# A change to a kernel

A Trainium2 kernel in raw Bass. Each change is traced through the code before it is run; then its result is given, and at the end why.

## The inputs

From the reference program:

~~~python
kernel_name = 'mk_sandwich_d1_jaxref_r2_320b6b'
_drawn_inputs = setup_inputs
def setup_inputs(seed: int=0):
    np.random.seed(seed)
    _w = jnp.asarray
    def _L0_attn_setup():
        import jax, jax.numpy as jnp
        import numpy as np
        D_MODEL = 512
        NUM_HEADS = 16
        HEAD_DIM = D_MODEL // NUM_HEADS
        ALPHA = 1.0
        key = jax.random.key(seed)
        ks = jax.random.split(key, 9)
        B, T, D = (2, 1024, D_MODEL)
        s = 1.0 / np.sqrt(D)
        inp = {'x': jax.random.normal(ks[0], (B, T, D), dtype=jnp.float32), 'Wq': jax.random.uniform(ks[1], (D, D), jnp.float32, -s, s), 'bq': jax.random.uniform(ks[2], (D,), jnp.float32, -s, s), 'Wk': jax.random.uniform(ks[3], (D, D), jnp.float32, -s, s), 'bk': jax.random.uniform(ks[4], (D,), jnp.float32, -s, s), 'Wv': jax.random.uniform(ks[5], (D, D), jnp.float32, -s, s), 'bv': jax.random.uniform(ks[6], (D,), jnp.float32, -s, s), 'Wo': jax.random.uniform(ks[7], (D, D), jnp.float32, -s, s), 'bo': jax.random.uniform(ks[8], (D,), jnp.float32, -s, s)}
        return inp
    _L0_attn_in = _L0_attn_setup()
    def _L0_ffn_setup():
        import jax, jax.numpy as jnp
        import numpy as np
        IN_FEATURES = 512
        ACT_BITS = 4
        def _hadamard(size: int) -> np.ndarray:
            h = np.array([[1.0]], dtype=np.float64)
            while h.shape[0] < size:
                h = np.block([[h, h], [h, -h]])
            return (h / np.sqrt(size)).astype(np.float32)
        def _quantize_activations(x, bits=ACT_BITS):
            pos = 2 ** (bits - 1) - 1
            neg = 2 ** (bits - 1)
            scale = jnp.clip(jnp.max(jnp.abs(jax.lax.stop_gradient(x)), axis=-1, keepdims=True), 1e-05) / pos
            q = jnp.clip(jnp.round(x / scale), -neg, pos) * scale
            return x + jax.lax.stop_gradient(q - x)
        def _ternary_quantize_ste(w):
            scale = jnp.clip(jnp.mean(jnp.abs(jax.lax.stop_gradient(w)), axis=1, keepdims=True), 1e-05)
            n = w / scale
            tern = jnp.where(n > 0.5, 1.0, jnp.where(n < -0.5, -1.0, 0.0))
            q = tern * scale
            return w + jax.lax.stop_gradient(q - w)
        key = jax.random.key(seed)
        k1, k2 = jax.random.split(key)
        x = jax.random.normal(k1, (8, 4096, IN_FEATURES), dtype=jnp.float32)
        bound = 1.0 / np.sqrt(IN_FEATURES)
        weight = jax.random.uniform(k2, (512, IN_FEATURES), dtype=jnp.float32, minval=-bound, maxval=bound)
        return {'x': x, 'weight': weight}
    _L0_ffn_in = _L0_ffn_setup()
    _d = {'L0_attn_x': _L0_attn_in['x'], 'L0_attn_Wq': _L0_attn_in['Wq'], 'L0_attn_bq': _L0_attn_in['bq'], 'L0_attn_Wk': _L0_attn_in['Wk'], 'L0_attn_bk': _L0_attn_in['bk'], 'L0_attn_Wv': _L0_attn_in['Wv'], 'L0_attn_bv': _L0_attn_in['bv'], 'L0_attn_Wo': _L0_attn_in['Wo'], 'L0_attn_bo': _L0_attn_in['bo'], 'L0_ffn_weight': _L0_ffn_in['weight']}
    _x0 = _d['L0_attn_x']
    _d['L0_attn_x'] = jax.random.normal(jax.random.fold_in(jax.random.key(seed), 1), (8, 1024, 512), dtype=_x0.dtype)
    del _x0
    return _d
def setup_inputs(seed=0):
    import zlib
    import numpy as np
    out = dict(_drawn_inputs(seed))
    spreads = {}
    factors = {}
    for name, (base, spread) in spreads.items():
        noise = np.random.default_rng([zlib.crc32(name.encode()), seed]).standard_normal(out[name].shape)
        drawn = base * np.exp(spread * noise) if base else spread * noise
        out[name] = jnp.asarray(drawn.astype(out[name].dtype))
    for name, factor in factors.items():
        out[name] = (out[name] * factor).astype(out[name].dtype)
    return out
~~~

## The kernel

This version passes the check below. Parts that the changes do not touch are left out, as marked.

~~~python
from contextlib import ExitStack
import concourse.bass as bass
from concourse import mybir
P = 128
B, T, D = 8, 1024, 512
NH, HD = 16, 32
TT = T // P
KC = D // P
HALF = T // 2
EPS = 1e-5
QMAX = 7.0
ROUND = 1.5 * 2.0 ** 23
SCALE = float(HD) ** -0.5
HAD = float(D) ** -0.5
LOW = -3.0e38
PRIME = 1
SX, SW = 2.0 ** 4, 2.0 ** 6
SQ = SX * SW
SS = SQ * SQ
RP = 3 * HD
# ... lines 21 to 25 left out
TP = 2
W2 = TP * P
# ... lines 28 to 34 stand in the diff
BACKW = 24
BW = BACKW + SUB
# ... lines 37 to 42 left out
AX_X = mybir.AxisListType.X
AX_XY = mybir.AxisListType.XY
def until(eng, sem, value):
    if value > 0:
        eng.wait_ge(sem, value)
def fast_path(nc, x, wqT, wkT, wvT, woT, bq, bk, bv, bo, wff, had16, identity, window, ident16,
              rows_const, headsel, out, flag_sb):
    with ExitStack() as ctx:
        def sb(name, shape, dt):
            return ctx.enter_context(nc.sbuf_tensor("f_" + name, shape, dt))
        def sem(name):
            return ctx.enter_context(nc.semaphore("f_" + name))
        def ps(name):
            return ctx.enter_context(nc.psum_tensor("f_" + name, [P, D], F32))
        ps_st = [ps("st0"), ps("st1")]
        ps_o = [ps("o0"), ps("o1")]
        ps_job = [ps(f"job{i}") for i in range(4)]
        def bank(kind, i=0):
            return ps_job[ORDER.index((kind, i)) % 4]
        W = {n: (sb(f"w{n}h", [P, KC, D], F16), sb(f"w{n}l", [P, KC, D], F16)) for n in "qkvo"}
        had = sb("had", [P, KC, D], F16)
        ternT = sb("ternT", [P, KC, D], BF16)
        xT = [(sb(f"xTh{i}", [P, KC, W2], F16), sb(f"xTl{i}", [P, KC, W2], F16)) for i in range(2)]
        OT = [(sb(f"OTh{i}", [P, KC, W2], F16), sb(f"OTl{i}", [P, KC, W2], F16)) for i in range(2)]
        stacks = [sb(f"stacks{i}", [P, 2, NH, W2], F16) for i in range(3)]
# ... lines 68 to 72 left out
        ident = sb("ident", [P, P], F32)
        identh = sb("identh", [P, P], F16)
        identb = sb("identb", [P, P], BF16)
        window_sb = sb("window", [P, 7 * BW], BF16)
        sel = sb("sel", [P, 4, P], BF16)
        ones = sb("ones", [P, HD], F32)
        bo_bc = sb("bo_bc", [P, D], F32)
        ffscale_bc = sb("ffscale_bc", [P, D], F32)
        bias = sb("bias", [P, 3, KC], F32)
# ... lines 82 to 96 left out
        guard = sb("guard", [P, 16], F32)
# ... lines 98 to 101 left out
        f_veps, f_rstd = col(4), col(6)
# ... lines 103 to 109 left out
        ffcol = small[:, 46:62].rearrange("p (a c) -> p a c", c=KC)
        minus_half = sb("minus_half", [P, TP], F32)
        round_col = sb("round_col", [P, 1], F32)
        fst = sb("fst", [P, TP, 6], F32)
# ... lines 114 to 124 stand in the diff
        xTh_made = sem("xTh_made")
        xTl_made = sem("xTl_made")
        f_veps_made = sem("f_veps_made")
        f_rstd_made = sem("f_rstd_made")
# ... lines 129 to 180 left out
        out_done = sem("out_done")
        guard_step = sem("guard_step")
        guard_spread = sem("guard_spread")
        wide = [t[:].bitcast(F32).rearrange("p m h n -> p (m h n)").rearrange("p (a c n) -> p a c n", a=2, n=D)
                for t in stacks]
        wstage = [wide[i // 2][:, i % 2] for i in range(4)]
        ffstage, fftmp = wide[2][:, 0], wide[2][:, 1]
# ... lines 188 to 197 stand in the diff
            return t[s // PER, s % PER * W2:(s % PER + 1) * W2, :].rearrange("(t p) n -> p t n", p=P)
        def parts(s):
            return ([(s, 0, 0, P, 2 * P)] + ([(s - 1, 1, 0, 0, P)] if s % PER else [])
                    + [(s, 1, 1, 3 * P, P)])
        @block.sync
        def _(sp):
# ... lines 204 to 226 stand in the diff
                for part, which in enumerate(((0, 2), (0, 3), (1, 2))):
                    pair = slice(which[0], which[1] + 1, which[1] - which[0])
                    for r in range(4):
                        sp.dma_start(stacks[n % 3][part * HD:(part + 1) * HD, :, 4 * r:4 * r + 4, :],
                                     stage[r * HD:(r + 1) * HD, pair, :, :]).then_inc(stacked, 16)
            def max_rows(s):
                sp.wait_ge(max_kept, s + 1)
                for part in range(2):
# ... lines 235 to 241 stand in the diff
                    until(sp, x1_made, TP * (s - 1))
                    sp.dma_start(xres[:], rows_of(x, s - 1)).then_inc(xres_in, 16)
                if has(s + 3) and s + 3 >= 2:
# ... lines 245 to 250 stand in the diff
            nc.gpsimd.memset(minus_half[:], -0.5).then_inc(pool_consts, 1)
# ... lines 252 to 258 stand in the diff
            def clear_future(s, g):
                pool.wait_ge(expd, NH * s + 4 * g + 4)
# ... lines 261 to 270 left out
            def finish_out(k):
                for t in range(TP):
                    pool.wait_ge(z_normed, TP * k + t + 1)
                    nc.gpsimd.tensor_tensor(z[:, t, :], z[:, t, :], x1[k % 2][:, t, :],
# ... lines 275 to 281 stand in the diff
                if has(n):
                    square_of(n, 0)
# ... lines 284 to 297 left out
                if has(k):
                    power(x_rstd, x_veps, x_veps_made, k + 1, x_rstd_made)
                if has(s):
                    clear_future(s, 3)
# ... lines 302 to 325 stand in the diff
                                     bank("x", t)[:].rearrange("p (c n) -> p c n", c=KC), ACT.Copy,
                                     scale=SX).then_inc(xTh_made, 1)
# ... lines 328 to 333 stand in the diff
                    nc.scalar.activation(stage[:, 2 * m, g, :], bank("qk", g)[:, m * W2:(m + 1) * W2], ACT.Identity,
                                         bias=bias[:, m, g:g + 1]).then_inc(qk_high, 1)
            def keep_v(n, t):
                act.wait_ge(v_product, TP * n + t + 1)
                until(act, pv_done, 4 * (n - 1))
                nc.scalar.activation(V[n % 3][:, t, :], bank("v", t)[:], ACT.Copy, scale=1.0 / SQ).then_inc(v_kept, 1)
            def keep_max(s):
                act.wait_ge(max_turned, s + 1)
                until(act, max_in, s * 32)
                nc.scalar.activation(mrow[:], bank("max")[0:4 * NH, 0:P // 2].bitcast(F16),
                                     ACT.Copy).then_inc(max_kept, 1)
            def exps(s, g, half):
                lo = 0 if s % PER else P
                for r in (2 * half, 2 * half + 1):
# ... lines 348 to 350 left out
                    nc.scalar.activation(PT[g % 2][:, r, lo:D], ps_st[r % 2][:, lo:D], ACT.Exp,
                                         scale=1.0 / SS).then_inc(expd, 1)
            def heads_high(s, g):
                act.wait_ge(o32_made, 4 * s + g + 1)
                nc.scalar.activation(OT[s % 2][0][:, g, :], o32[:, g % 2, :],
                                     ACT.Identity, bias=bias[:, 2, g:g + 1]).then_inc(OTh_made, 1)
            def x2_high(k, t):
                act.wait_ge(x2_turned, TP * k + t + 1)
                until(act, h_product, TP * k + t - 1)
                nc.scalar.activation(x2T[0][:, :, t * P:(t + 1) * P],
                                     bank("turn", t)[:].rearrange("p (c n) -> p c n", c=KC), ACT.Copy,
                                     scale=SX).then_inc(x2h_made, 1)
            def round_levels(k, t):
                act.wait_ge(qinv_made, TP * k + t + 1)
                nc.scalar.activation(y[:, t, :], bank("h", t)[:], ACT.Identity, bias=round_col[:],
                                     scale=qinv[:, t:t + 1]).then_inc(rounded, 1)
            def keep_q(k, t):
                act.wait_ge(q_turned, TP * k + t + 1)
                until(act, f_product, TP * k + t - 1)
                nc.scalar.activation(qT[:, :, t * P:(t + 1) * P],
                                     bank("q", t)[:, 0:D // 2].bitcast(BF16).rearrange("p (c n) -> p c n", c=KC),
                                     ACT.Copy).then_inc(qT_made, 1)
            def norm_z(k):
                act.wait_ge(z_cols, k + 1)
# ... lines 375 to 384 stand in the diff
                    keep_q(k - 1, 0)
                if has(n):
                    qk_high_part(n, 1)
                if has(k - 1):
# ... lines 389 to 400 stand in the diff
                if has(k - 1):
                    norm_z(k - 1)
# ... lines 403 to 409 left out
                if has(s):
# ... lines 411 to 416 stand in the diff
                    x2_high(k, 0)
# ... lines 418 to 427 left out
                if has(m):
                    front_high(m, 1)
                if has(k):
# ... lines 431 to 471 stand in the diff
            def note(ins):
                bsteps[0] += 1
                ins.then_inc(back_step, 1)
            def settled():
                dve.wait_ge(back_step, bsteps[0])
            def front_stats(m):
                dve.wait_ge(xin_in[m % 2], (m // 2 + 1) * 16)
                for t in range(TP):
                    fnote(nc.vector.bn_stats(fst[:, t, :], xin[m % 2][:, t, :]))
                until(dve, xn_made, TP * m)
                dve.wait_ge(front_step, fsteps[0])
                for t in range(TP):
                    fnote(nc.vector.bn_aggr(f_mv[:, t, :], fst[:, t, :]))
                dve.wait_ge(front_step, fsteps[0])
                nc.vector.tensor_scalar(f_veps, f_mv[:, :, 1], EPS, None, ALU.add).then_inc(f_veps_made, 1)
            def front_norm(m):
                dve.wait_ge(f_rstd_made, m + 1)
                for t in range(TP):
                    nc.vector.tensor_scalar(xin[m % 2][:, t, :], xin[m % 2][:, t, :], f_mv[:, t, 0:1],
                                            f_rstd[:, t:t + 1], ALU.subtract, ALU.mult).then_inc(xn_made, 1)
            def front_low(m, t):
                dve.wait_ge(xTh_made, TP * m + t + 1)
                cols = slice(t * P, (t + 1) * P)
                nc.vector.scalar_tensor_tensor(xT[m % 2][1][:, :, cols],
                                               bank("x", t)[:].rearrange("p (c n) -> p c n", c=KC), SX,
                                               xT[m % 2][0][:, :, cols], ALU.mult, ALU.subtract)\
                  .then_inc(xTl_made, 1)
            def qk_low_part(n, g):
# ... lines 500 to 502 left out
                for m in range(2):
                    nc.vector.scalar_tensor_tensor(stage[:, 2 * m + 1, g, :], bank("qk", g)[:, m * W2:(m + 1) * W2],
                                                   bias[:, m, g:g + 1], stage[:, 2 * m, g, :], ALU.add,
                                                   ALU.subtract).then_inc(qk_low, 1)
            def keep_norms(n):
                dve.wait_ge(norms_product, n + 1)
                nc.vector.tensor_reduce(nmax[:, n:n + 1], bank("norms")[:], AX_X, ALU.max).then_inc(norms_kept, 1)
            def maxima(n, i):
# ... lines 511 to 513 left out
                nc.vector.tensor_reduce(rmax[:, n % 2, 4 * i:4 * i + 4],
                                        bank("s", i)[:, 0:4 * BW].rearrange("q (i k) -> q i k", k=BW),
                                        AX_X, ALU.max).then_inc(max_found, 1)
            def split_max(n):
                dve.wait_ge(max_found, 8 * n + 8)
                nc.vector.tensor_reduce(mmin[:, n:n + 1], rmax[:, n % 2, :], AX_X, ALU.min).then_inc(min_found, 1)
# ... lines 520 to 526 left out
            def normalise(s, g):
                dve.wait_ge(pv_done, 4 * s + g + 1)
                until(dve, OTl_made, 4 * s + g - 1)
                nc.vector.reciprocal(o32[:, g % 2, :], ps_o[g % 2][:, W2:D]).then_inc(recip_made, 1)
# ... lines 531 to 538 left out
            def statistics(which, src, mv):
                for t in range(TP):
                    note(nc.vector.bn_stats(bst[:, which, t, :], src[:, t, :]))
                settled()
                for t in range(TP):
                    note(nc.vector.bn_aggr(mv[:, t, :], bst[:, which, t, :]))
# ... lines 545 to 550 stand in the diff
                dve.wait_ge(y_made, TP * k + TP)
# ... lines 552 to 564 left out
            def x2_norm(k):
                dve.wait_ge(x_rstd_made, k + 1)
                for t in range(TP):
                    nc.vector.tensor_scalar(y[:, t, :], x1[k % 2][:, t, :], x_mv[:, t, 0:1], x_rstd[:, t:t + 1],
                                            ALU.subtract, ALU.mult).then_inc(x2_made, 1)
            def x2_low(k, t):
                dve.wait_ge(x2h_made, TP * k + t + 1)
                nc.vector.scalar_tensor_tensor(x2T[1][:, :, t * P:(t + 1) * P],
                                               bank("turn", t)[:].rearrange("p (c n) -> p c n", c=KC), SX,
                                               x2T[0][:, :, t * P:(t + 1) * P], ALU.mult,
                                               ALU.subtract).then_inc(x2l_made, 1)
# ... lines 576 to 587 left out
            def level(k, t):
                dve.wait_ge(rounded, TP * k + t + 1)
                nc.vector.tensor_scalar(q16[:, t, :], y[:, t, :], ROUND, QMAX, ALU.subtract,
# ... lines 591 to 598 stand in the diff
                dve.wait_ge(z_made, TP * k + TP)
# ... lines 600 to 603 left out
            def z_columns(k):
                dve.wait_ge(z_rstd_made, k + 1)
                note(nc.vector.tensor_tensor(z_mul, z_rstd, qscale, ALU.mult))
                settled()
# ... lines 608 to 619 stand in the diff
                    front_stats(m)
# ... lines 621 to 624 left out
                if has(m):
                    front_norm(m)
                if has(n):
                    qk_low_part(n, 2)
                if has(k - 1):
# ... lines 630 to 635 stand in the diff
                if has(k):
# ... lines 637 to 683 left out
            def judged(ins):
                gs[0] += 1
                ins.then_inc(guard_step, 1)
                dve.wait_ge(guard_step, gs[0])
            dve.wait_ge(norms_kept, STEPS)
# ... lines 689 to 691 left out
            dve.wait_ge(min_found, STEPS)
# ... lines 693 to 702 left out
            judged(nc.vector.tensor_reduce(g1[:, 0:1], passed[:, 0:12], AX_X, ALU.min))
# ... lines 704 to 725 stand in the diff
                    for a, b in ((0, 0), (1, 0), (0, 1)):
                        mm = pe.matmul(dst, lhs[a](c), rhs[b](c), start=(n == 0), stop=(n == 3 * KC - 1))
# ... lines 728 to 736 left out
            def claim(kind, i, step):
# ... lines 738 to 740 left out
                for before in range(at - 4, -3 * len(ORDER), -4):
                    turn, slot = divmod(before, len(ORDER))
                    kind, i = ORDER[slot]
                    if has(turn + AHEAD[kind]):
                        pe.wait_ge(*emptied[kind](turn + AHEAD[kind], i))
                        break
            def front_tile(m, t):
                claim("x", t, m)
                pe.wait_ge(xn_made, TP * m + t + 1)
                for c in range(KC):
                    mm = pe.transpose(bank("x", t)[:, c * P:(c + 1) * P], xin[m % 2][:, t, c * P:(c + 1) * P],
                                      ident[:])
                mm.then_inc(front_turned, 1)
            def qk(n, g):
# ... lines 755 to 760 stand in the diff
                                       [lambda c, h=h: w[h][:, c, g * P:(g + 1) * P] for h in range(2)],
                                       [lambda c, h=h: xT[n % 2][h][:, c, :] for h in range(2)])
# ... lines 763 to 774 stand in the diff
            def scores(n, i):
# ... lines 776 to 779 left out
                dst = bank("s", i)
# ... lines 781 to 802 left out
            def keys(s, g, half):
                if g == 0 and half == 0:
# ... lines 805 to 810 stand in the diff
                    for js, J, I, at, w in parts(s):
                        mm = pe.matmul(ps_st[r % 2][:, at:at + w], Ks[js % 3][:, h, J * P:(J + 1) * P],
                                       Qs[s % 3][:, h, I * P:I * P + w], start=True, stop=True)
                    mm.then_inc(keyed, 1)
            def weigh(s, g):
                pe.wait_ge(masked, 4 * s + g + 1)
# ... lines 817 to 822 stand in the diff
                    for summing in range(2):
                        for r in range(4):
                            rows = slice(r * HD, (r + 1) * HD)
                            mm = pe.matmul(ps_o[g % 2][rows, summing * W2 + o:summing * W2 + o + w],
# ... lines 827 to 832 left out
            def out_product(k, t):
# ... lines 834 to 839 stand in the diff
                              [lambda c, h=h: W["o"][h][:, c, :] for h in range(2)]).then_inc(y_product, 1)
            def turn_x2(k, t):
                claim("turn", t, k)
# ... lines 843 to 854 left out
            def turn_q(k, t):
                claim("q", t, k)
                pe.wait_ge(q_made, TP * k + t + 1)
                for c in range(KC):
                    mm = pe.transpose(bank("q", t)[:, 0:D // 2].bitcast(BF16)[:, c * P:(c + 1) * P],
                                      q16[:, t, c * P:(c + 1) * P], identb[:])
# ... lines 861 to 872 stand in the diff
                if has(s):
# ... lines 874 to 900 left out
                if has(s):
                    keys(s, 2, 0)
                    weigh(s, 1)
                if has(n):
                    values(n, 0)
# ... lines 906 to 916 stand in the diff
                if has(s):
                    keys(s, 3, 1)
# ... lines 919 to 941 left out
def general_path(nc, x, wqT, wkT, wvT, woT, bq, bk, bv, bo, wff, hadamard, identity, decay, maskT, rank3, out):
    with ExitStack() as ctx:
        def sb(name, shape, dt):
            return ctx.enter_context(nc.sbuf_tensor("g_" + name, shape, dt))
        def sem(name):
            return ctx.enter_context(nc.semaphore("g_" + name))
        bank = ctx.enter_context(nc.psum_tensor("g_bank", [P, 2 * T], F32))
# ... lines 949 to 952 left out
        ident = sb("ident", [P, P], F32)
        identb = sb("identb", [P, P], BF16)
# ... lines 955 to 962 left out
        bo_bc = sb("bo_bc", [P, D], F32)
        ffscale_bc = sb("ffscale_bc", [P, D], F32)
        tern = sb("tern", [P, KC, D], BF16)
        ternT = sb("ternT", [P, KC, D], BF16)
        ffcol = sb("ffcol", [P, 4, KC], F32)
        X = sb("X", [P, TT, D], F32)
        Y = sb("Y", [P, TT, D], F32)
# ... lines 970 to 989 left out
        consts_in = sem("consts_in")
        ffw_in = sem("ffw_in")
        pool_consts = sem("pool_consts")
        identb_made = sem("identb_made")
        ff_sums = sem("ff_sums")
        ff_step = sem("ff_step")
        tern_turned = sem("tern_turned")
        tern_kept = sem("tern_kept")
        ffscale_spread = sem("ffscale_spread")
        ffscale_kept = sem("ffscale_kept")
        bqs_made = sem("bqs_made")
        x_in = sem("x_in")
        out_done = sem("out_done")
# ... lines 1003 to 1038 left out
        def _(sp):
            n = 0
            for name, src in (("q", wqT), ("k", wkT), ("v", wvT), ("o", woT)):
                sp.dma_start(w_sb[name][:], src.rearrange("(c p) n -> p c n", p=P)).then_inc(consts_in, 16)
            sp.dma_start(had[:], hadamard.rearrange("(c p) n -> p c n", p=P)).then_inc(consts_in, 16)
            sp.dma_start(ident[:], identity).then_inc(consts_in, 16)
            sp.dma_start(decay_sb[:], decay).then_inc(consts_in, 16)
            sp.dma_start(maskT_sb[:], maskT).then_inc(consts_in, 16)
            sp.dma_start(key_rows[:], rank3[0]).then_inc(consts_in, 16)
            sp.dma_start(query_rows[:], rank3[1]).then_inc(consts_in, 16)
            with nc.allow_non_contiguous_dma(reason="two bias columns of 2 KiB"):
                sp.dma_start(bqk[:, 0, :], bq.rearrange("(c p) -> p c", p=P)).then_inc(consts_in, 16)
                sp.dma_start(bqk[:, 1, :], bk.rearrange("(c p) -> p c", p=P)).then_inc(consts_in, 16)
            sp.dma_start(bv_bc[:], bv.partition_broadcast(P)).then_inc(consts_in, 16)
# ... lines 1053 to 1076 left out
        def _(act):
# ... lines 1078 to 1081 left out
            for c in range(KC):
                if c >= 2:
                    act.wait_ge(ff_sums, c - 1)
                nc.scalar.activation(PT[:, c % 2, 0:D], Y[:, c, :], ACT.Abs,
                                     accum_out=ffcol[:, 0, c:c + 1]).then_inc(ff_sums, 1)
# ... lines 1087 to 1400 left out
    window = np.where(at <= il % SUB, (at - il % SUB) * SS, LOW)
    window = np.tile(window, (1, 7))
# ... lines 1403 to 1406 left out
    K, S = 2.0 ** 15, 2.0 ** 5
# ... lines 1408 to 1419 left out
    rows_const = np.repeat(np.stack([query_rows, key_rows], axis=1)[:, :, None, :], NH, axis=2).astype(np.float16)
    headsel = np.zeros((P, 4, P))
    for i in range(4):
        headsel[np.arange(P), i, HD * i + np.arange(P) // HD] = 1.0
    identity = np.eye(P, dtype=np.float32)
# ... lines 1425 to 1460 left out
~~~

## The check

Each version is built for the chip and then run in the instruction-level simulator with its race detector on. The run must end, and the outputs must be finite and agree with the reference within bounds. A version can fail by a data race, a semaphore race, a deadlock, NaN or inf, wrong values, a read of memory that it has not written, or a refusal by the build. The simulator fills memory that was never written with NaN and refuses most reads of bytes that still belong to an earlier tile.

## Change 1, to the kernel above

~~~diff
--- before.py
+++ after.py
@@ -28,7 +28,7 @@
 STEPS = B * T // W2
 PER = T // W2
 ORDER = (("qk", 0), ("max", 0), ("q", 0), ("qk", 1), ("q", 1), ("qk", 2), ("f", 0), ("qk", 3), ("f", 1), ("y", 0),
-         ("y", 1), ("v", 0), ("s", 0), ("s", 1), ("v", 1), ("turn", 0), ("turn", 1), ("norms", 0), ("s", 2), ("s", 3),
+         ("y", 1), ("v", 0), ("v", 1), ("s", 0), ("s", 1), ("turn", 0), ("turn", 1), ("norms", 0), ("s", 2), ("s", 3),
          ("x", 0), ("h", 0), ("s", 4), ("s", 5), ("s", 6), ("s", 7), ("x", 1), ("h", 1))
 AHEAD = {"x": 2, "qk": 1, "v": 1, "norms": 1, "s": 1, "max": 0, "y": -1, "turn": -1, "h": -1, "q": -2, "f": -2}
 SUB = P // 2
@@ -114,11 +114,22 @@
         bst = sb("bst", [P, 3, TP, 6], F32)
         consts_in = sem("consts_in")
         rows_in = sem("rows_in")
-        w_in = sem("w_in")
+        w_in = [sem(f"w_in{i}") for i in range(4)]
+        ff_in = sem("ff_in")
+        ident_in = sem("ident_in")
+        bias_in = sem("bias_in")
+        bo_in = sem("bo_in")
         pool_consts = sem("pool_consts")
-        setup_act = sem("setup_act")
-        setup_dve = sem("setup_dve")
-        setup_pe = sem("setup_pe")
+        identb_made = sem("identb_made")
+        w_high = sem("w_high")
+        w_low = sem("w_low")
+        bias_step = sem("bias_step")
+        ff_abs = sem("ff_abs")
+        ff_step = sem("ff_step")
+        tern_turned = sem("tern_turned")
+        tern_kept = sem("tern_kept")
+        ffscale_spread = sem("ffscale_spread")
+        ffscale_kept = sem("ffscale_kept")
         xin_in = [sem(f"xin_in{i}") for i in range(2)]
         xn_made = sem("xn_made")
         front_turned = sem("front_turned")
@@ -188,10 +199,11 @@
         fftern = PT[0][:, 0:2, :].bitcast(BF16).rearrange("p a n -> p (a n)").rearrange("p (c n) -> p c n", n=D)
         WSCALE = {"q": SW * SCALE, "k": SW, "v": SW, "o": SW}
         whole_ones = y[:, 0, 0:P]
-        WLOADS, CLOADS = 4 + 1 + 4 + 1, 4
-        SETUP_DVE = 1 + 2 * 4 + 5 + 3 + 3 * KC
-        SETUP_ACT = 1 + 4 + KC + KC + 1
+        CLOADS = 4
+        FF_STEPS = 3 + 3 * KC
         block = ctx.enter_context(nc.Block())
+        def tern_bank(c):
+            return ps_st[c // 2][:, c % 2 * W2:(c % 2 + 1) * W2].bitcast(BF16)
         def has(s):
             return 0 <= s < STEPS
         def rows_of(t, s):
@@ -204,23 +216,31 @@
             def load_front(m):
                 until(sp, front_turned, TP * (m - 1))
                 sp.dma_start(xin[m % 2][:], rows_of(x, m)).then_inc(xin_in[m % 2], 16)
-            for i, src in enumerate((wqT, wkT, wvT, woT)):
-                sp.dma_start(wstage[i], src.rearrange("(c p) n -> p c n", p=P)).then_inc(w_in, 16)
-            sp.dma_start(ffstage, wff.rearrange("(c p) n -> p c n", p=P)).then_inc(w_in, 16)
-            with nc.allow_non_contiguous_dma(reason="bias columns of 2 KiB"):
-                for i, src in enumerate((bq, bk, bv)):
-                    sp.dma_start(bias[:, i, :], src.rearrange("(c p) -> p c", p=P)).then_inc(w_in, 16)
-                sp.dma_start(guard[:, 12:16], bo.rearrange("(c p) -> p c", p=P)).then_inc(w_in, 16)
-            sp.dma_start(ident[:], identity).then_inc(w_in, 16)
+            def load_weights(i, src):
+                sp.dma_start(wstage[i], src.rearrange("(c p) n -> p c n", p=P)).then_inc(w_in[i], 16)
+            def load_bias(dst, src):
+                with nc.allow_non_contiguous_dma(reason="bias columns of 2 KiB"):
+                    sp.dma_start(dst, src.rearrange("(c p) -> p c", p=P)).then_inc(bias_in, 16)
+            def load_rows(i):
+                sp.dma_start(stacks[i][RP:P], rows_const).then_inc(rows_in, 16)
             load_front(0)
+            sp.dma_start(ident[:], identity).then_inc(ident_in, 16)
+            load_weights(0, wqT)
+            load_weights(1, wkT)
+            load_bias(bias[:, 0, :], bq)
+            load_bias(bias[:, 1, :], bk)
+            load_weights(2, wvT)
+            load_weights(3, woT)
+            load_bias(bias[:, 2, :], bv)
+            load_bias(guard[:, 12:16], bo)
+            sp.dma_start(ffstage, wff.rearrange("(c p) n -> p c n", p=P)).then_inc(ff_in, 16)
+            load_front(1)
+            sp.dma_start(sel[:], headsel).then_inc(consts_in, 16)
+            sp.dma_start(window_sb[:], window).then_inc(consts_in, 16)
             sp.dma_start(identh[:], ident16).then_inc(consts_in, 16)
             sp.dma_start(had[:], had16.rearrange("(c p) n -> p c n", p=P)).then_inc(consts_in, 16)
-            sp.dma_start(window_sb[:], window).then_inc(consts_in, 16)
-            sp.dma_start(sel[:], headsel).then_inc(consts_in, 16)
-            load_front(1)
-            sp.wait_ge(setup_dve, SETUP_DVE)
-            for t in stacks:
-                sp.dma_start(t[RP:P], rows_const).then_inc(rows_in, 16)
+            sp.wait_ge(w_low, 2)
+            load_rows(0)
             def restack(n):
                 sp.wait_ge(qk_low, 8 * n + 8)
                 until(sp, keyed, NH * (n - 1))
@@ -235,7 +255,7 @@
                     sp.dma_start(
                         Qs[s % 3][RP + part:RP + part + 1, :, :].rearrange("q h (i l) -> q (h i) l", l=P),
                         mrow[part * 2 * NH:(part + 1) * 2 * NH, :]).then_inc(max_in, 16)
-            for s in range(-2, STEPS + 1):
+            for s in range(-1, STEPS + 1):
                 if has(s):
                     max_rows(s)
                 if has(s - 1):
@@ -245,6 +265,11 @@
                     load_front(s + 3)
                 if has(s + 1):
                     restack(s + 1)
+                if s == -1:
+                    sp.wait_ge(w_low, 4)
+                    load_rows(1)
+                    sp.wait_ge(ff_step, FF_STEPS)
+                    load_rows(2)
         @block.gpsimd
         def _(pool):
             nc.gpsimd.memset(ones[:], 1.0 / SQ).then_inc(pool_consts, 1)
@@ -252,7 +277,7 @@
             nc.gpsimd.memset(round_col[:], ROUND).then_inc(pool_consts, 1)
             nc.gpsimd.memset(whole_ones, 1.0).then_inc(pool_consts, 1)
             pool.wait_ge(pool_consts, 4)
-            pool.dma_start(bo_bc[:], bo.partition_broadcast(P)).then_inc(out_done, 16)
+            pool.dma_start(bo_bc[:], bo.partition_broadcast(P)).then_inc(bo_in, 16)
             def power(dst, src, made, value, done):
                 pool.wait_ge(made, value)
                 nc.gpsimd.tensor_tensor(dst, src, minus_half[:], ALU.pow).then_inc(done, 1)
@@ -275,7 +300,8 @@
                                             ALU.add).then_inc(out_made, 1)
                 pool.wait_ge(out_made, TP * k + TP)
                 pool.dma_start(rows_of(out, k), z[:]).then_inc(out_done, 16)
-            for s in range(-2, STEPS + 2):
+            power(f_rstd, f_veps, f_veps_made, 1, f_rstd_made)
+            for s in range(-1, STEPS + 2):
                 n, m, k = s + 1, s + 2, s - 1
                 if has(m):
                     power(f_rstd, f_veps, f_veps_made, m + 1, f_rstd_made)
@@ -302,24 +328,25 @@
             pool.wait_ge(guard_step, 4)
             nc.gpsimd.partition_all_reduce(guard2[:], guard[:], P, bass.bass_isa.ReduceOp.max)\
               .then_inc(guard_spread, 1)
-            pool.wait_ge(out_done, 16 * (STEPS + 1))
+            pool.wait_ge(out_done, 16 * STEPS)
         @block.scalar
         def _(act):
-            act.wait_ge(w_in, 16 * WLOADS)
-            nc.scalar.activation(identb[:], ident[:], ACT.Copy).then_inc(setup_act, 1)
-            for i, n in enumerate("qkvo"):
-                nc.scalar.activation(W[n][0][:], wstage[i], ACT.Copy, scale=WSCALE[n]).then_inc(setup_act, 1)
-            for c in range(KC):
-                nc.scalar.activation(fftmp[:, c, :], ffstage[:, c, :], ACT.Abs,
-                                     accum_out=ffcol[:, 0, c:c + 1]).then_inc(setup_act, 1)
-            for c in range(KC):
-                act.wait_ge(setup_pe, c + 1)
-                bank_c = ps_job[c]
-                nc.scalar.activation(ternT[:, c, :], bank_c[:, 0:D // 2].bitcast(BF16),
-                                     ACT.Copy).then_inc(setup_act, 1)
-            act.wait_ge(setup_pe, KC + 1)
-            nc.scalar.activation(ffscale_bc[:], ps_o[0][:], ACT.Copy).then_inc(setup_act, 1)
-            act.wait_ge(setup_dve, SETUP_DVE)
+            act.wait_ge(pool_consts, 4)
+            def weights_high(i):
+                act.wait_ge(w_in[i], 16)
+                n = "qkvo"[i]
+                nc.scalar.activation(W[n][0][:], wstage[i], ACT.Copy, scale=WSCALE[n]).then_inc(w_high, 1)
+            def sum_ff():
+                act.wait_ge(ff_in, 16)
+                for c in range(KC):
+                    nc.scalar.activation(fftmp[:, c, :], ffstage[:, c, :], ACT.Abs,
+                                         accum_out=ffcol[:, 0, c:c + 1]).then_inc(ff_abs, 1)
+            def keep_tern():
+                for c in range(KC):
+                    act.wait_ge(tern_turned, c + 1)
+                    nc.scalar.activation(ternT[:, c, :], tern_bank(c), ACT.Copy).then_inc(tern_kept, 1)
+                act.wait_ge(ffscale_spread, 1)
+                nc.scalar.activation(ffscale_bc[:], ps_o[0][:], ACT.Copy).then_inc(ffscale_kept, 1)
             def front_high(m, t):
                 act.wait_ge(front_turned, TP * m + t + 1)
                 nc.scalar.activation(xT[m % 2][0][:, :, t * P:(t + 1) * P],
@@ -328,6 +355,8 @@
             def qk_high_part(n, g):
                 act.wait_ge(qk_product, 4 * n + g + 1)
                 if g == 0:
+                    if n == 0:
+                        act.wait_ge(bias_step, 4)
                     until(act, stacked, n * (16 * 12))
                     until(act, squared, n * 4)
                 for m in range(2):
@@ -375,10 +404,18 @@
                 for t in range(TP):
                     nc.scalar.activation(z[:, t, :], z[:, t, :], ACT.Identity, bias=z_off[:, t:t + 1],
                                          scale=z_mul[:, t:t + 1]).then_inc(z_normed, 1)
-            for s in range(-2, STEPS + 2):
+            act.wait_ge(ident_in, 16)
+            nc.scalar.activation(identb[:], ident[:], ACT.Copy).then_inc(identb_made, 1)
+            weights_high(0)
+            front_high(0, 0)
+            front_high(0, 1)
+            weights_high(1)
+            for s in range(-1, STEPS + 2):
                 n, m, k = s + 1, s + 2, s - 1
                 if has(n):
                     qk_high_part(n, 0)
+                if s == -1:
+                    weights_high(2)
                 if has(s):
                     keep_max(s)
                 if has(k - 1):
@@ -389,12 +426,16 @@
                     keep_q(k - 1, 1)
                 if has(k):
                     heads_high(k, 3)
+                if s == -1:
+                    weights_high(3)
                 if has(n):
                     qk_high_part(n, 2)
                 if has(s):
                     exps(s, 0, 0)
                 if has(n):
                     qk_high_part(n, 3)
+                if s == -1:
+                    sum_ff()
                 if has(s):
                     exps(s, 0, 1)
                     exps(s, 1, 0)
@@ -411,6 +452,8 @@
                     exps(s, 2, 1)
                 if has(n):
                     keep_v(n, 1)
+                if s == -1:
+                    keep_tern()
                 if has(s):
                     exps(s, 3, 0)
                 if has(k):
@@ -431,41 +474,50 @@
                     round_levels(k, 1)
         @block.vector
         def _(dve):
-            made = [0]
-            def setup(ins):
-                made[0] += 1
-                ins.then_inc(setup_dve, 1)
-                dve.wait_ge(setup_dve, made[0])
-            dve.wait_ge(w_in, 16 * WLOADS)
-            dve.wait_ge(consts_in, 16 * CLOADS)
-            dve.wait_ge(out_done, 16)
-            setup(nc.vector.memset(guard[:, 4:8], 0.0))
-            for i, n in enumerate("qkvo"):
-                setup(nc.vector.tensor_reduce(guard[:, i:i + 1], wstage[i], AX_XY, ALU.max,
-                                              apply_absolute_value=True))
-                dve.wait_ge(setup_act, 2 + i)
-                setup(nc.vector.scalar_tensor_tensor(W[n][1][:], wstage[i], WSCALE[n], W[n][0][:],
-                                                     ALU.mult, ALU.subtract))
-            setup(nc.vector.tensor_reduce(guard[:, 4:5], bias[:], AX_XY, ALU.max, apply_absolute_value=True))
-            setup(nc.vector.tensor_reduce(guard[:, 5:6], guard[:, 12:16], AX_X, ALU.max,
-                                          apply_absolute_value=True))
-            setup(nc.vector.memset(guard[:, 9:16], 0.0))
-            setup(nc.vector.tensor_scalar(bias[:, 0, :], bias[:, 0, :], SQ * SCALE, None, ALU.mult))
-            setup(nc.vector.tensor_scalar(bias[:, 1:3, :], bias[:, 1:3, :], SQ, None, ALU.mult))
-            dve.wait_ge(setup_act, 1 + 4 + KC)
-            setup(nc.vector.tensor_scalar(ffcol[:, 1, :], ffcol[:, 0, :], 1.0 / D, 1e-5, ALU.mult, ALU.max))
-            setup(nc.vector.tensor_scalar(ffcol[:, 2, :], ffcol[:, 1, :], 0.5, None, ALU.mult))
-            setup(nc.vector.tensor_scalar(ffcol[:, 3, :], ffcol[:, 1, :], -0.5, None, ALU.mult))
-            for c in range(KC):
-                setup(nc.vector.tensor_scalar(fftmp[:, c, :], ffstage[:, c, :], ffcol[:, 3, c:c + 1], None,
-                                              ALU.is_lt))
-                setup(nc.vector.scalar_tensor_tensor(fftern[:, c, :], ffstage[:, c, :], ffcol[:, 2, c:c + 1],
-                                                     fftmp[:, c, :], ALU.is_gt, ALU.subtract))
-            for c in range(KC):
-                setup(nc.vector.tensor_scalar(z[:, 0, c * P:(c + 1) * P], ident[:], ffcol[:, 1, c:c + 1],
-                                              None, ALU.mult))
-            assert made[0] == SETUP_DVE, made[0]
             fsteps, bsteps = [0], [0]
+            def weights_low(i):
+                dve.wait_ge(w_high, i + 1)
+                n = "qkvo"[i]
+                nc.vector.scalar_tensor_tensor(W[n][1][:], wstage[i], WSCALE[n], W[n][0][:],
+                                               ALU.mult, ALU.subtract).then_inc(w_low, 1)
+            def scale_bias():
+                dve.wait_ge(bias_in, 16 * 4)
+                nc.vector.tensor_reduce(guard[:, 4:5], bias[:], AX_XY, ALU.max,
+                                        apply_absolute_value=True).then_inc(bias_step, 1)
+                nc.vector.tensor_reduce(guard[:, 5:6], guard[:, 12:16], AX_X, ALU.max,
+                                        apply_absolute_value=True).then_inc(bias_step, 1)
+                dve.wait_ge(bias_step, 2)
+                nc.vector.tensor_scalar(bias[:, 0, :], bias[:, 0, :], SQ * SCALE, None, ALU.mult).then_inc(bias_step, 1)
+                nc.vector.tensor_scalar(bias[:, 1:3, :], bias[:, 1:3, :], SQ, None, ALU.mult).then_inc(bias_step, 1)
+            def weight_guards():
+                dve.wait_ge(bias_step, 4)
+                nc.vector.memset(guard[:, 6:16], 0.0).then_inc(bias_step, 1)
+                for i, n in enumerate("qkvo"):
+                    nc.vector.tensor_reduce(guard[:, i:i + 1], W[n][0][:], AX_XY, ALU.max,
+                                            apply_absolute_value=True).then_inc(bias_step, 1)
+                dve.wait_ge(bias_step, 9)
+                for i, n in enumerate("qkvo"):
+                    nc.vector.tensor_scalar(guard[:, i:i + 1], guard[:, i:i + 1], 1.0 / WSCALE[n], None,
+                                            ALU.mult).then_inc(bias_step, 1)
+            def ternary():
+                made = [0]
+                def step(ins):
+                    made[0] += 1
+                    ins.then_inc(ff_step, 1)
+                    dve.wait_ge(ff_step, made[0])
+                dve.wait_ge(ff_abs, KC)
+                step(nc.vector.tensor_scalar(ffcol[:, 1, :], ffcol[:, 0, :], 1.0 / D, 1e-5, ALU.mult, ALU.max))
+                step(nc.vector.tensor_scalar(ffcol[:, 2, :], ffcol[:, 1, :], 0.5, None, ALU.mult))
+                step(nc.vector.tensor_scalar(ffcol[:, 3, :], ffcol[:, 1, :], -0.5, None, ALU.mult))
+                for c in range(KC):
+                    step(nc.vector.tensor_scalar(fftmp[:, c, :], ffstage[:, c, :], ffcol[:, 3, c:c + 1], None,
+                                                 ALU.is_lt))
+                    step(nc.vector.scalar_tensor_tensor(fftern[:, c, :], ffstage[:, c, :], ffcol[:, 2, c:c + 1],
+                                                        fftmp[:, c, :], ALU.is_gt, ALU.subtract))
+                for c in range(KC):
+                    step(nc.vector.tensor_scalar(z[:, 0, c * P:(c + 1) * P], ident[:], ffcol[:, 1, c:c + 1],
+                                                 None, ALU.mult))
+                assert made[0] == FF_STEPS, made[0]
             def fnote(ins):
                 fsteps[0] += 1
                 ins.then_inc(front_step, 1)
@@ -545,6 +597,8 @@
                 settled()
             def y_out(k, t):
                 dve.wait_ge(y_product, TP * k + t + 1)
+                if k == 0 and t == 0:
+                    dve.wait_ge(bo_in, 16)
                 nc.vector.scalar_tensor_tensor(y[:, t, :], bank("y", t)[:], 1.0 / (SQ * SW), bo_bc[:],
                                                ALU.mult, ALU.add).then_inc(y_made, 1)
             def y_stats(k):
@@ -591,8 +645,10 @@
                                         ALU.min).then_inc(q_made, 1)
             def scale_out(k, t):
                 dve.wait_ge(f_product, TP * k + t + 1)
+                if k == 0 and t == 0:
+                    dve.wait_ge(ffscale_kept, 1)
                 if t == 0:
-                    dve.wait_ge(out_done, 16 * k + 16)
+                    until(dve, out_done, 16 * k)
                 nc.vector.tensor_tensor(z[:, t, :], bank("f", t)[:], ffscale_bc[:], ALU.mult).then_inc(z_made, 1)
             def z_stats(k):
                 note(nc.vector.tensor_tensor(qscale2, qscale, qscale, ALU.mult))
@@ -608,12 +664,21 @@
                 note(nc.vector.tensor_tensor(z_off, z_mv[:, :, 0], z_mul, ALU.mult))
                 settled()
                 nc.vector.tensor_tensor(z_off, y_off, z_off, ALU.subtract).then_inc(z_cols, 1)
-            for s in range(-2, STEPS + 2):
+            front_stats(0)
+            front_norm(0)
+            front_low(0, 0)
+            front_low(0, 1)
+            weights_low(0)
+            weights_low(1)
+            scale_bias()
+            for s in range(-1, STEPS + 2):
                 n, m, k = s + 1, s + 2, s - 1
                 if has(k - 1):
                     level(k - 1, 1)
                 if has(n):
                     qk_low_part(n, 0)
+                if s == -1:
+                    weights_low(2)
                 if has(k):
                     normalise(k, 3)
                 if has(m):
@@ -630,6 +695,11 @@
                     scale_out(k - 1, 0)
                 if has(n):
                     qk_low_part(n, 3)
+                if s == -1:
+                    weights_low(3)
+                    ternary()
+                if s == 0:
+                    weight_guards()
                 if has(k - 1):
                     scale_out(k - 1, 1)
                     z_stats(k - 1)
@@ -704,22 +774,20 @@
             judged(nc.vector.tensor_scalar(flag_sb[:], g1[:, 0:1], -1.0, 1.0, ALU.mult, ALU.add))
         @block.tensor
         def _(pe):
-            pe.wait_ge(consts_in, 16 * CLOADS)
             pe.wait_ge(pool_consts, 4)
-            pe.wait_ge(setup_act, 1)
-            for kc in range(KC):
-                bank_c = ps_job[kc]
+            pe.wait_ge(ident_in, 16)
+            def turn_tern():
+                for kc in range(KC):
+                    for c in range(KC):
+                        pe.wait_ge(ff_step, 3 + 2 * (c + 1))
+                        mm = pe.transpose(tern_bank(kc)[:, c * P:(c + 1) * P],
+                                          fftern[:, c, kc * P:(kc + 1) * P], identb[:])
+                    mm.then_inc(tern_turned, 1)
+                pe.wait_ge(ff_step, FF_STEPS)
                 for c in range(KC):
-                    pe.wait_ge(setup_dve, SETUP_DVE - 12 + 2 * (c + 1))
-                    mm = pe.transpose(bank_c[:, 0:D // 2].bitcast(BF16)[:, c * P:(c + 1) * P],
-                                      fftern[:, c, kc * P:(kc + 1) * P], identb[:])
-                mm.then_inc(setup_pe, 1)
-            pe.wait_ge(setup_dve, SETUP_DVE)
-            for c in range(KC):
-                mm = pe.matmul(ps_o[0][:, c * P:(c + 1) * P], whole_ones, z[:, 0, c * P:(c + 1) * P],
-                               start=True, stop=True)
-            mm.then_inc(setup_pe, 1)
-            pe.wait_ge(setup_act, SETUP_ACT)
+                    mm = pe.matmul(ps_o[0][:, c * P:(c + 1) * P], whole_ones, z[:, 0, c * P:(c + 1) * P],
+                                   start=True, stop=True)
+                mm.then_inc(ffscale_spread, 1)
             def split_product(dst, lhs, rhs):
                 n = 0
                 for c in range(KC):
@@ -755,6 +823,8 @@
                 claim("qk", g, n)
                 if g == 0:
                     pe.wait_ge(xTl_made, TP * (n + 1))
+                    if n == 0:
+                        pe.wait_ge(w_low, 2)
                 for m in range(2):
                     w = W["qk"[m]]
                     mm = split_product(bank("qk", g)[:, m * W2:(m + 1) * W2],
@@ -763,12 +833,16 @@
                 mm.then_inc(qk_product, 1)
             def values(n, t):
                 claim("v", t, n)
+                if n == 0 and t == 0:
+                    pe.wait_ge(w_low, 3)
                 split_product(bank("v", t)[:],
                               [lambda c, h=h: xT[n % 2][h][:, c, t * P:(t + 1) * P] for h in range(2)],
                               [lambda c, h=h: W["v"][h][:, c, :] for h in range(2)]).then_inc(v_product, 1)
             def norms(n):
                 claim("norms", 0, n)
                 pe.wait_ge(squared, 4 * n + 4)
+                if n == 0:
+                    pe.wait_ge(consts_in, 16 * CLOADS)
                 for i in range(4):
                     mm = pe.matmul(bank("norms")[:], sel[:, i, :], square[:, i, :], start=(i == 0), stop=(i == 3))
                 mm.then_inc(norms_product, 1)
@@ -805,6 +879,7 @@
                     pe.wait_ge(max_in, (s + 1) * 32)
                     if s == 0:
                         pe.wait_ge(rows_in, 16 * 3)
+                        pe.wait_ge(tern_kept, KC)
                 for r in (2 * half, 2 * half + 1):
                     h = 4 * r + g
                     until(pe, expd, NH * s + 4 * g + r - 1)
@@ -817,6 +892,8 @@
                 until(pe, o32_made, 4 * s + g - 1)
                 if g == 0:
                     pe.wait_ge(v_kept, TP * s + TP)
+                    if s == 0:
+                        pe.wait_ge(ffscale_kept, 1)
                 blocks = parts(s)
                 for n, (js, J, I, at, w) in enumerate(blocks):
                     o = I * P
@@ -834,6 +911,8 @@
                 claim("y", t, k)
                 if t == 0:
                     pe.wait_ge(OTl_made, 4 * k + 4)
+                    if k == 0:
+                        pe.wait_ge(w_low, 4)
                 tile = slice(t * P, (t + 1) * P)
                 split_product(bank("y", t)[:],
                               [lambda c, h=h: OT[k % 2][h][:, c, tile] for h in range(2)],
@@ -861,12 +940,16 @@
                 mm.then_inc(q_turned, 1)
             def second(k, t):
                 claim("f", t, k)
+                if k == 0 and t == 0:
+                    pe.wait_ge(tern_kept, KC)
                 pe.wait_ge(qT_made, TP * k + t + 1)
                 for c in range(KC):
                     mm = pe.matmul(bank("f", t)[:], qT[:, c, t * P:(t + 1) * P], ternT[:, c, :],
                                    start=(c == 0), stop=(c == KC - 1))
                 mm.then_inc(f_product, 1)
-            for s in range(-2, STEPS + 2):
+            front_tile(0, 0)
+            front_tile(0, 1)
+            for s in range(-1, STEPS + 2):
                 n, m, k = s + 1, s + 2, s - 1
                 if has(n):
                     qk(n, 0)
@@ -906,11 +989,15 @@
                 if has(s):
                     keys(s, 2, 1)
                 if has(n):
+                    values(n, 1)
+                if s == -1:
+                    turn_tern()
+                if has(s):
+                    keys(s, 3, 0)
+                if has(n):
                     scores(n, 0)
                     scores(n, 1)
-                    values(n, 1)
-                if has(s):
-                    keys(s, 3, 0)
+                if has(s):
                     weigh(s, 2)
                 if has(k):
                     turn_x2(k, 0)
~~~

### Trace

1. Hunks in order.
- `ORDER`: ("v",1) moves ahead of ("s",0); `ps_job` banks of v1, s0, s1 change.
- Semaphores: `w_in` becomes four; `ff_in`, `ident_in`, `bias_in`, `bo_in`, `identb_made`, `w_high`, `w_low`, `bias_step`, `ff_abs`, `ff_step`, `tern_turned`, `tern_kept`, `ffscale_spread`, `ffscale_kept` replace `setup_*`.
- `FF_STEPS` = 15; `tern_bank(c)` lies in `ps_st[c // 2]`.
- Sync: loads reordered; `load_rows(i)` split; loop from -1.
- Pool: `bo_bc` counts on `bo_in`; first `power` hoisted; final `out_done` wait 16·STEPS.
- ACT: setup split into `weights_high`, `sum_ff`, `keep_tern`, placed before the loop and in trip -1.
- DVE: `weights_low`, `scale_bias`, `weight_guards`, `ternary`; new waits in `y_out`, `scale_out`.
- PE: `turn_tern` in trip -1; first-use waits; `values(n, 1)` and `keys(s, 3, 0)` move before `scores(n, 0)`.

2. Banks. New indices: v0 11, v1 12, s0 13, s1 14, turn0 15, giving banks 3, 0, 1, 2, 3; the length stays 28. `claim` waits on the entry four back: v1 on f1, s0 on y0, s1 on y1, turn0 on v0, turn1 on v1, norms on s0, s2 on s1. PE now issues v0, v1, s0, s1, turn0, which matches. The full ACT and DVE order of the emptying calls is left out. Printed: `keep_v(n, 1)` precedes `x2_high(k, 0)`, so v1 is emptied before ACT needs turn0.

3. `out_done`. The `bo_bc` load is removed from the count. `scale_out(0, 0)` waits 0, k=1 waits 16, k=31 waits 496; the end waits 512. Each equals the number of earlier stores. `y_out(0, 0)` waits `bo_in` 16.

4. Prologue for deadlock. DVE `front_stats(0)` gives `f_veps_made` 1, pool `power` gives `f_rstd_made` 1, `front_norm(0)` gives `xn_made` 2, PE `front_tile(0, t)` follows `ident_in`. ACT: `weights_high(0)`, `front_high`, `weights_high(1)`; DVE `weights_low(0)`, `(1)` give `w_low` 2; `qk(0, 0)` starts. `scale_bias` waits `bias_in` 64, all four loads, and reaches `bias_step` 4 for `qk_high_part(0, 0)`; `qk_low_part` is covered through ACT's `qk_high`, whose wait line is left out. `weights_high(2)`, `(3)` wait only on DMAs. `sum_ff` gives `ff_abs` 4, `ternary` reaches 15 before DVE needs any `scores`, `turn_tern` feeds `keep_tern`. No cycle appears.

5. Staging inside `stacks`. `wstage[0..1]` is `stacks[0]`, `wstage[2..3]` is `stacks[1]`, `ffstage`/`fftmp` is `stacks[2]`. `load_rows(0)` and `restack(0)` follow `sp.wait_ge(w_low, 2)`, which follows the ACT reads through `w_high`. `load_rows(1)` and `restack(1)` follow `w_low` 4; `stacks[2]` writes follow `ff_step` 15. `weight_guards` now reads `W[n][0]`, not the staging.

6. `rows_in`. Does a reader of rows `RP:P` run before `keys(0, 0, 0)` waits 48? `scores(0, i)` runs in trip -1. Its body is left out, so whether it reads those rows or waits on `rows_in` cannot be told. A wait of 48 there would still be met, since `load_rows(2)` needs only `ternary`.

7. `consts_in`. The DVE wait and the PE top wait are gone. `norms(0)` waits 64, covering `sel`, and later `identh` and `had` use. Are `window_sb` or `identh` read earlier? By `ORDER`, s0 (13) and s1 (14) precede norms (17), so `scores(0, 0)` and `scores(0, 1)` issue before that wait. `window_sb` holds 7·BW columns of a mask for the `s` banks; `dst = bank("s", i)` is printed, but the lines that would read it are left out. A risk exists and cannot be settled.

8. `identb`. Written by ACT: `nc.scalar.activation(identb[:], ident[:], ACT.Copy).then_inc(identb_made, 1)`. The old `pe.wait_ge(setup_act, 1)` is gone and no printed line waits on `identb_made`. PE reads it in `turn_tern`. Is the write ordered anyway? PE waits `ff_step`, which follows `ff_abs` 4 from later ACT instructions, and earlier `w_low` 2, which follows `w_high`. The Trainium skill, PSUM — Partial Sum Buffer, states that the ScalarE queue is strict FIFO, and that attached increments fire on completion; it does not say that a later completion implies an earlier write landed. Many waited ACT steps lie between, so the physical risk is small, but the chain rests on same-engine order alone.

9. Same-engine neighbours. `weights_low(i)` increments are unwaited by DVE but touch disjoint buffers. In `scale_bias` the in-place scalings follow `dve.wait_ge(bias_step, 2)`. `weight_guards`: memset of `guard[:, 6:16]` follows `bias_step` 4, after the read of `guard[:, 12:16]`; count 4+1+4 = 9 matches the wait; the last four scalings bring 13 and are not waited on. The next reader of `guard` is the final check, after many self-waits such as `judged`; the pool reads after `guard_step` 4. The reads of `W[n][0]` follow `w_high` 4, observed in `weights_low(3)`.

10. `tern_bank`. Each is 256 fp32 columns, 512 bf16, so c=0,1 share `ps_st[0]` and c=2,3 share `ps_st[1]`. Before, each c had its own `ps_job[c]`. PE in `turn_tern`: kc=0 writes bytes 0..1023 of `ps_st[0]`, increments `tern_turned` to 1, then kc=1 writes bytes 1024..2047 of the same bank; its waits on `ff_step` 5, 7, 9, 11 are already met. ACT in `keep_tern`: `act.wait_ge(tern_turned, 1)`, then reads `tern_bank(0)` on all 128 partitions. Does PE wait for `tern_kept` before kc=1? No such line is in `turn_tern`. ACT arrives just after `keep_v(0, 1)`, which depends on `values(0, 1)`, the PE work directly before `turn_tern`, so it is ready at once. The read of `ps_st[0]` and the transposes of kc=1 into it are unordered; the same holds for c=2 against kc=3 in `ps_st[1]`. The Trainium skill, PSUM — Partial Sum Buffer, states that a TensorE write and a ScalarE read on one bank and quadrant collide even at disjoint columns, with wrong data for the reader. This is a bank conflict.

11. Later users. `keys(0, 0, 0)` waits `tern_kept` 4 before reusing `ps_st`; `weigh(0, 0)` waits `ffscale_kept` before `ps_o[0]`. `fftern` aliases `PT[0]`; `exps(0, 0, 0)` follows `keep_tern` on ACT, which waited `tern_turned` 4. `whole_ones` in `y` is overwritten by `y_out(0, 0)` and `z` by `scale_out(0, 0)`, both after `ffscale_spread` through PE order and `ffscale_kept`. ACT's dropped `setup_dve` wait is replaced by `bias_step` 4. The semaphore count grows by 14; the total cannot be formed.

12. Weighing. The printed lines show one missing order on every schedule: `keep_tern` reading `tern_bank(0)` while `turn_tern` writes `tern_bank(1)` in the same bank, in trip -1. The possible early read of `window_sb` or the constant rows in `scores(0, 0)` comes after it on PE, rests on unseen lines and would also be a data race. The `identb` chain is weaker still. The version is expected to fail with a PSUM bank conflict.

Verdict before the run: it fails with a data race (chance of passing: 17 in 100).

### Result

The version failed with a data race.

~~~text
PsumBankConflict: PSUM bank conflict (core 0): Activation READ(f_st0) and the earlier PE WRITE(f_st0) both use PSUM bank 0, partitions 0-31, and nothing orders them: the earlier instruction is PE instruction #136 and engine Activation is only synchronized with PE instructions through #132.
Prior Instruction I-9989 :  PE Matmult wait:S[f_ff_step]>=11 out=[dt.bfloat16@f_st0_set+896:[[1024, 128], [1, 128]]] in=[dt.bfloat16@f_identb_set:[[128, 128], [1, 128]], dt.bfloat16@f_PT0_set+1664:[[4096, 128], [1, 128]]] start_tensor_calc=True stop_tensor_calc=True is_transpose=True tile_size=(128, 128) tile_position=(0, 0)  update:S[f_tern_turned]++1
Current Instruction I-1748 : ACT Activation wait:S[f_tern_turned]>=1 out=[dt.bfloat16@f_ternT_set:[[2048, 128], [1, 512]]] in=[dt.bfloat16@f_st0_set:[[1024, 128], [1, 512]], 0, 1, 0] func=ActivationFunctionType.Copy  update:S[f_tern_kept]++1
~~~

## Trying a fix

Step 10 found it: the ACT read of `f_st0` waits for `f_tern_turned` 1, while PE #136 writes the bank's other half. `keep_tern` must await both tiles of a bank. The possibly early `window_sb` read of step 7 also gets a wait.

~~~diff
--- before.py
+++ after.py
@@ -344,5 +344,5 @@
             def keep_tern():
                 for c in range(KC):
-                    act.wait_ge(tern_turned, c + 1)
+                    act.wait_ge(tern_turned, c // 2 * 2 + 2)
                     nc.scalar.activation(ternT[:, c, :], tern_bank(c), ACT.Copy).then_inc(tern_kept, 1)
                 act.wait_ge(ffscale_spread, 1)
@@ -848,4 +848,6 @@
                 mm.then_inc(norms_product, 1)
             def scores(n, i):
+                if n == 0 and i == 0:
+                    pe.wait_ge(consts_in, 16 * CLOADS)
                 claim("s", i, n)
                 if i == 0:
~~~

ACT now reads `ps_st[0]` after count 2 and `ps_st[1]` after count 4, so no transpose into a bank is left when its read begins. PE never waits for `tern_kept` inside `turn_tern`, so no cycle arises. The four loads behind `consts_in` 64 are issued before any wait on `w_low`. What remains is a second fault in left-out lines, such as the body of `scores`; that is the main doubt. Chance of passing: 77 in 100.

The patched version passed the check.

The run confirms the pair of waits in `keep_tern`: no transpose into a bank is left when its copy begins. That cures the fault and gives up overlapping a bank's first copy with its second tile's transposes. The wait in `scores` guesses at left-out lines; no run tested it alone, so it is unproven. The patched version was not run on a chip.

## Why change 1 failed

The bank rule decides, although the columns are disjoint: the Trainium skill, PSUM — Partial Sum Buffer, states that two engines on one bank and quadrant collide even at different addresses. Before the change each c had its own `ps_job[c]`, which made the wait on `c + 1` enough. By the same page, a chip on which the two accesses overlap raises `PSUM_COLLISION` and can give the reader wrong data (not run).

The trace in hindsight. The forecast before the run was right; step 10 decided it and named the reported pair. Step 3 slips in its unit: each count is 16 times the number of earlier stores, not that number. Step 8 rested on ScalarE order for `identb`, and steps 2, 4, 6 and 7 on left-out lines. The patched version keeps `identb_made` unwaited in the printed lines, and the simulator accepts that, which settles nothing about the chip. It adds a wait on `consts_in` before `scores(0, 0)`, so its pass does not tell whether step 7's risk was real.

To carry over. When a change moves PSUM staging so that several chunks share one bank, check that every access by another engine to that bank and quadrant is ordered before or after the read, whichever columns it touches. Either the reader waits for the other writes into the bank, as in this patch, or those writes wait for the reader.
